# A change to a kernel

A Trainium2 kernel in Tile. Each change is traced through the code before it is run; then its result is given, and at the end why.

## The inputs

From the reference program:

~~~python
kernel_name = 'mk_conv_seq_d2_conv_nhwc256_a2aab9'
def setup_inputs(seed: int = 0):
    np.random.seed(seed)
    _w = jnp.asarray
    def _rec_inputs():
        import jax
        import jax.numpy as jnp
        _gk = jax.random.key(seed)
        x = -0.0002928 + 1 * jax.random.normal(jax.random.fold_in(_gk, 1), (4, 64, 64, 256), jnp.float32)
        return x
    x = _rec_inputs()
    def _L0_conv_setup():
        import jax, jax.numpy as jnp
        import numpy as np
        C = 256
        CQK = C // 8
        key = jax.random.key(seed)
        ks = jax.random.split(key, 8)
        B, H, W = (4, 64, 64)
        inputs = jax.random.normal(ks[0], (B, H, W, C), dtype=jnp.float32)
        s = 1.0 / np.sqrt(C)
        Wq = jax.random.normal(ks[1], (C, CQK), dtype=jnp.float32) * s
        bq = jnp.zeros((CQK,), dtype=jnp.float32)
        Wk = jax.random.normal(ks[2], (C, CQK), dtype=jnp.float32) * s
        bk = jnp.zeros((CQK,), dtype=jnp.float32)
        Wv = jax.random.normal(ks[3], (C, C), dtype=jnp.float32) * s
        bv = jnp.zeros((C,), dtype=jnp.float32)
        gamma = jnp.float32(0.7)
        return {'inputs': inputs, 'Wq': Wq, 'bq': bq, 'Wk': Wk, 'bk': bk, 'Wv': Wv, 'bv': bv, 'gamma': gamma}
    _L0_conv_all = _L0_conv_setup()
    _L0_conv_in = {k: v for k, v in _L0_conv_all.items() if k in ('Wq', 'bq', 'Wk', 'bk', 'Wv', 'bv', 'gamma', )}
    del _L0_conv_all
    def _L1_conv_setup():
        import jax, jax.numpy as jnp
        import numpy as np
        B, H, W, C = (4, 64, 64, 256)
        CQK, CV = (C // 8, C // 2)
        key = jax.random.key(seed)
        ks = jax.random.split(key, 5)
        s = lambda cin: 1.0 / np.sqrt(cin)
        return {'x': jax.random.normal(ks[0], (B, H, W, C), jnp.float32), 'Wf': jax.random.normal(ks[1], (C, CQK), jnp.float32) * s(C), 'bf': jnp.zeros((CQK,), jnp.float32), 'Wg': jax.random.normal(ks[2], (C, CQK), jnp.float32) * s(C), 'bg': jnp.zeros((CQK,), jnp.float32), 'Wh': jax.random.normal(ks[3], (C, CV), jnp.float32) * s(C), 'bh': jnp.zeros((CV,), jnp.float32), 'Wo': jax.random.normal(ks[4], (CV, C), jnp.float32) * s(CV), 'bo': jnp.zeros((C,), jnp.float32)}
    _L1_conv_all = _L1_conv_setup()
    _L1_conv_in = {k: v for k, v in _L1_conv_all.items() if k in ('Wf', 'bf', 'Wg', 'bg', 'Wh', 'bh', 'Wo', 'bo', )}
    del _L1_conv_all
    return {
        "x": x,
        "L0_conv_Wq": _L0_conv_in["Wq"],
        "L0_conv_bq": _L0_conv_in["bq"],
        "L0_conv_Wk": _L0_conv_in["Wk"],
        "L0_conv_bk": _L0_conv_in["bk"],
        "L0_conv_Wv": _L0_conv_in["Wv"],
        "L0_conv_bv": _L0_conv_in["bv"],
        "L0_conv_gamma": _L0_conv_in["gamma"],
        "L1_conv_Wf": _L1_conv_in["Wf"],
        "L1_conv_bf": _L1_conv_in["bf"],
        "L1_conv_Wg": _L1_conv_in["Wg"],
        "L1_conv_bg": _L1_conv_in["bg"],
        "L1_conv_Wh": _L1_conv_in["Wh"],
        "L1_conv_bh": _L1_conv_in["bh"],
        "L1_conv_Wo": _L1_conv_in["Wo"],
        "L1_conv_bo": _L1_conv_in["bo"],
    }
~~~

## The kernel

This version passes the check below. Parts that the changes do not touch are left out, as marked.

~~~python
from contextlib import ExitStack
import concourse.bass as bass
import concourse.tile as tile
from concourse import mybir
from concourse.masks import make_identity
from concourse._compat import with_exitstack
F32 = mybir.dt.float32
F32R = mybir.dt.float32r
I32 = mybir.dt.int32
AF = mybir.ActivationFunctionType
ALU = mybir.AluOpType
AX = mybir.AxisListType
P = 128
QB = 512
QB0 = 256
NT = QB // P
S = 32
DOWN = 2.0**-13
EPS = 2.0**-12
UP = 2.0**12
AHEAD = 3
OUT_AT = "5a 6b 11a 12b 13b 14b"
FIRST_OUT_AT = "2a 3a 5a 5b 5b 6b"
LATE_OUT_AT = "9b 10b 12b"
MOVED_AT = 1
KEEP, AHEAD_OF = 3, 1.0
Q_AHEAD = 6
VALUES_FROM = {7: 7 * 16 + 5, 6: 6 * 16 + 9}
VALUES_AT = [(0, ())] + [(2 * j - 2, (3, 7)) for j in range(1, 6)] + [(10, (1, 5, 9)), (13, (1, 5, 9))]
WIDE = 8
MANUAL_FROM = 8
SEEN_FROM, SEEN_EVERY = 17, 6
SPLIT1 = (0, 2, 4, 6, 8, 10, 12, 14)
MOVED_LAST = (2, 3, 4, 5, 6, 7, 8)
WHOLE_LAST = (12, 14)
MOVED_IMAGE = (2, 3, 5, 6, 8, 9, 11, 12)
MOVED_SUMS = (3, 5, 7, 9, 11, 14)
SUM_MIN, SUM_MAX, VALUE_MAX, GAMMA_MAX = 2.0**-64, 2.0**96, 2.0**16, 2.0**14
def general_path(tc, x, w0, w1, wo, bo, gamma, out):
    nc = tc.nc
    B, N, C = x.shape
    NCC, NB, NI = C // P, N // QB, N // (2 * P)
    D = w0[0].shape[1]
    CV = (w0[4].shape[1], w1[4].shape[1])
    with ExitStack() as ctx:
        const = ctx.enter_context(tc.tile_pool(name="g_const", bufs=1))
        data = ctx.enter_context(tc.tile_pool(name="g_data", bufs=1))
        work = ctx.enter_context(tc.tile_pool(name="g_work", bufs=2))
        ps_st = ctx.enter_context(tc.tile_pool(name="g_ps_st", bufs=2, space=bass.MemoryType.PSUM))
        ps_acc = ctx.enter_context(tc.tile_pool(name="g_ps_acc", bufs=1, space=bass.MemoryType.PSUM))
        ps_side = ctx.enter_context(tc.tile_pool(name="g_ps_side", bufs=2, space=bass.MemoryType.PSUM))
        ident = const.tile([P, P], F32, name="g_ident")
        make_identity(nc, ident)
        ones = const.tile([P, P], F32, name="g_ones")
        nc.vector.memset(ones, 1.0)
        sel = const.tile([P, P], F32, name="g_sel")
        nc.vector.memset(sel, 0.0)
        for g in (D, 64 + D):
            nc.vector.memset(sel[:, g : g + 1], -1.0)
        wq, wk, bq, bk, wv, bv = [], [], [], [], [], []
        for l, (q_w, q_b, k_w, k_b, v_w, v_b) in enumerate((w0, w1)):
            for w_list, b_list, w_dram, b_dram, extra, what in (
                (wq, bq, q_w, q_b, 0.0, "q"),
                (wk, bk, k_w, k_b, 1.0, "k"),
            ):
                w_sb = const.tile([P, NCC, P], F32, name=f"g_w{what}{l}")
                nc.vector.memset(w_sb, 0.0)
                b_sb = const.tile([P, 1], F32, name=f"g_b{what}{l}")
                nc.vector.memset(b_sb, 0.0)
                for g in (0, 64):
                    nc.vector.memset(b_sb[g + D : g + D + 1, :], extra)
                    nc.sync.dma_start(w_sb[:, :, g : g + D], w_dram.rearrange("(c p) d -> p c d", p=P))
                    nc.sync.dma_start(b_sb[g : g + D, :], b_dram.rearrange("(d o) -> d o", o=1))
                w_list.append(w_sb)
                b_list.append(b_sb)
            v_sb = const.tile([P, NCC, CV[l]], F32, name=f"g_wv{l}")
            nc.sync.dma_start(v_sb, v_w.rearrange("(c p) d -> p c d", p=P))
            wv.append(v_sb)
            vb_sb = const.tile([P, CV[l]], F32, name=f"g_bv{l}")
            nc.sync.dma_start(vb_sb, v_b.partition_broadcast(P))
            bv.append(vb_sb)
        wo_sb = const.tile([P, C], F32, name="g_wo")
        nc.sync.dma_start(wo_sb, wo)
        bo_sb = const.tile([P, C], F32, name="g_bo")
        nc.sync.dma_start(bo_sb, bo.partition_broadcast(P))
        gamma_sb = const.tile([P, 1], F32, name="g_gamma")
        nc.sync.dma_start(gamma_sb, gamma.partition_broadcast(P))
        def side_psum(name):
            return ps_side.tile([P, QB], F32, tag="g_side", name=name)
        with tc.For_i(0, B, 1, name="g_images") as b:
            xT = []
            for j in range(NB):
                x_nat = work.tile([P, NT, C], F32, tag="g_x_nat", name=f"g_x_nat_{j}")
                src = x[bass.ds(b, 1), j * QB : (j + 1) * QB, :].rearrange("b (t p) c -> p (b t) c", p=P)
                nc.sync.dma_start(x_nat, src)
                xT.append(data.tile([P, NCC, QB], F32, tag="g_xT", bufs=NB, name=f"g_xT_{j}"))
# ... lines 97 to 101 left out
            for l in range(2):
                q_t, k_t, v_t = [], [], []
                for j in range(NB):
                    for dst, w_sb, b_sb, what in ((q_t, wq[l], bq[l], "q"), (k_t, wk[l], bk[l], "k")):
                        dst.append(data.tile([P, QB], F32, tag=f"g_{what}", bufs=NB, name=f"g_{what}_{l}_{j}"))
# ... lines 107 to 110 left out
                    v_t.append(data.tile([P, NT, CV[l]], F32, tag=f"g_v{l}", bufs=NB, name=f"g_v_{l}_{j}"))
# ... lines 112 to 119 left out
                for j in range(NB):
                    m8 = work.tile([P, NT, NB], F32, tag="g_m8", name=f"g_m8_{l}_{j}")
                    diag = work.tile([P, NT, P], F32, tag="g_diag", name=f"g_diag_{l}_{j}")
                    for t in range(NT):
                        for kb in range(NB):
# ... lines 125 to 128 left out
                            )
                            nc.vector.reduce_max(m8[:, t, kb : kb + 1], ps, axis=AX.X)
                        m = work.tile([P, 1], F32, tag="g_m", name=f"g_m_{l}_{j}_{t}")
                        nc.vector.reduce_max(m, m8[:, t, :], axis=AX.X)
                        nc.vector.tensor_scalar(diag[:, t, :], ident, m, None, ALU.mult)
                    ps = side_psum(f"g_psr_{l}_{j}")
                    nc.tensor.matmul(ps, sel, diag.rearrange("p t q -> p (t q)"), start=True, stop=True)
                    nc.vector.tensor_add(q_t[j], q_t[j], ps)
                    acc = ps_acc.tile([P, NCC, QB], F32, tag="g_acc", name=f"g_acc_{l}_{j}")
                    p_sum = work.tile([P, 2, QB], F32, tag="g_p_sum", name=f"g_p_sum_{l}_{j}")
                    for i in range(NI):
                        st = ps_st.tile([P, 2, QB], F32, tag="g_st", name=f"g_st_{l}_{j}_{i}")
# ... lines 141 to 147 left out
                        p = work.tile([P, 2, QB], F32, tag="g_p", name=f"g_p_{l}_{j}_{i}")
# ... lines 149 to 153 left out
                        for c in range(CV[l] // P):
                            for g in range(2):
                                kt = 2 * i + g
                                nc.tensor.matmul(
# ... lines 158 to 160 left out
                                    start=(kt == 0),
                                    stop=(kt == 2 * NI - 1),
                                )
                    ps = side_psum(f"g_pss_{l}_{j}")
                    for g in range(2):
                        nc.tensor.matmul(ps, ones, p_sum[:, g, :], start=(g == 0), stop=(g == 1))
                    r = work.tile([P, QB], F32, tag="g_r", name=f"g_r_{l}_{j}")
                    nc.vector.reciprocal(r, ps)
                    o_sb = work.tile([P, NCC, QB], F32, tag="g_o", name=f"g_o_{l}_{j}")
                    for c in range(CV[l] // P):
                        nc.vector.tensor_mul(o_sb[:, c, :], acc[:, c, :], r)
                    if l == 0:
                        nc.vector.tensor_scalar(o_sb, o_sb, gamma_sb, None, ALU.mult)
                        nc.vector.tensor_add(xT[j], xT[j], o_sb)
                        continue
                    y = work.tile([P, NT, C], F32, tag="g_y", name=f"g_y_{j}")
# ... lines 177 to 188 left out
def fast_path(ctx: ExitStack, tc: tile.TileContext, x, w0, w1, wo, bo, gamma, out, off):
    nc = tc.nc
    B, N, C = x.shape
    NCC = C // P
    NB = N // QB
    D = w0[0].shape[1]
    CV = (w0[4].shape[1], w1[4].shape[1])
    W = C + 2
    ROW = C + 4
    assert C == 2 * P and CV == (C, P) and D == 32 and N % QB == 0
    G = (4, 2)
    NQ = (N // QB0, N // QB)
    NI = (N // (G[0] * P), N // (G[1] * P))
    NS = QB0 // P
    NH = N // QB0
    split = [[l == 0 or i in SPLIT1 for i in range(NI[l])] for l in range(2)]
    V1 = NI[1] - sum(split[1])
    PER_LAYER = NQ[0] * NI[0]
    PER_IMAGE = 2 * PER_LAYER
    assert NQ[1] * NI[1] == PER_LAYER
    const = ctx.enter_context(tc.tile_pool(name="const", bufs=1))
    data = ctx.enter_context(tc.tile_pool(name="data", bufs=1))
    work = ctx.enter_context(tc.tile_pool(name="work", bufs=2))
    dram = ctx.enter_context(tc.tile_pool(name="dram", bufs=1, space=bass.MemoryType.DRAM))
    ps_main = ctx.enter_context(tc.tile_pool(name="ps_main", bufs=1, space=bass.MemoryType.PSUM))
    ps_side = ctx.enter_context(tc.tile_pool(name="ps_side", bufs=2, space=bass.MemoryType.PSUM))
    turned = {}
    def load_squares(key, tokens):
        t = work.tile([P, NCC, QB0], F32, tag="squares", bufs=2, name="squares_" + "_".join(map(str, key)))
        for c in range(NCC):
            for a in range(P // S):
                ch = c * P + a * S
                nc.sync.dma_start(
                    t[a * S : (a + 1) * S, c, :].rearrange("j (b i) -> j b i", i=S),
                    tokens[:, ch : ch + S].rearrange("(b j) i -> j b i", j=S),
                )
        turned[key] = t
    def load_half(b, h):
        if b < B and h < NH:
            load_squares((b, 0, h), x[b, h * QB0 : (h + 1) * QB0, :])
    rows = {}
    LEAD_BUFS = sum(split[1])
    LEAD = V1 // NS
    def load_first(h):
        if h < NH:
            tiles = []
            for n in range(h * NS, (h + 1) * NS):
                tiles.append(data.tile([P, C], F32, tag="v1", bufs=V1, name=f"x_nat_{n}"))
                nc.sync.dma_start(tiles[-1], x[0, n * P : (n + 1) * P, :])
            rows[0, 0, h] = (tiles, ident)
    ident = work.tile([P, NT, QB0], F32, tag="moved", bufs=1, name="ident")[:, 0, :P]
    for h in range(LEAD):
        load_first(h)
    make_identity(nc, ident)
    ident_dram = dram.tile([P, P], F32, name="ident_dram")
    nc.sync.dma_start(ident_dram, ident)
    ones = const.tile([P, 1], F32, name="ones")
    nc.vector.memset(ones, 1.0)
    quarters = const.tile([P, NT], F32, name="quarters")
    nc.vector.memset(quarters, 0.0)
    for t in range(NT):
        nc.vector.memset(quarters[t * S : (t + 1) * S, t : t + 1], 1.0)
    inverse = const.tile([P, 2, N // P], F32, name="inverse")
    seen_v = const.tile([P, 2, B * NH], F32, name="seen_v")
    down = const.tile([P, 1], F32, name="down")
    nc.vector.memset(down, -DOWN)
    nc.vector.memset(seen_v, 0.0)
    wqk, bqk, wv = [], [], []
    bv1 = const.tile([P, 1], F32, name="bv1")
    gamma_sb = const.tile([P, 1], F32, name="gamma")
    wo_sb = const.tile([P, C], F32, name="wo")
    for l, (q_w, q_b, k_w, k_b, v_w, v_b) in enumerate((w0, w1)):
        queue = (nc.scalar, nc.gpsimd)[l]
        w_sb = work.tile([P, NCC, 2 * D], F32, tag="small", bufs=4, name=f"wqk_whole{l}")
        b_sb = const.tile([P, 1], F32, name=f"bqk{l}")
        for g, w_dram, b_dram in ((0, q_w, q_b), (D, k_w, k_b)):
            queue.dma_start(w_sb[:, :, g : g + D], w_dram.rearrange("(c p) d -> p c d", p=P))
            queue.dma_start(b_sb[2 * D + g : 3 * D + g, :], b_dram.rearrange("(d o) -> d o", o=1))
        w_parts = const.tile([P, NCC, 4 * D], F32R, name=f"wqk{l}")
        high, low = w_parts[:, :, : 2 * D], w_parts[:, :, 2 * D :]
        nc.scalar.copy(high, w_sb)
        nc.vector.tensor_sub(low, w_sb, high.bitcast(F32))
        wqk.append(w_parts)
        bqk.append(b_sb)
        v_sb = const.tile([P, NCC, CV[l]], F32, name=f"wv{l}")
        queue.dma_start(v_sb, v_w.rearrange("(c p) d -> p c d", p=P))
        wv.append(v_sb)
    nc.gpsimd.dma_start(bv1, w1[5].rearrange("(c o) -> c o", o=1))
    nc.gpsimd.dma_start(wo_sb, wo)
    nc.gpsimd.dma_start(gamma_sb, gamma.partition_broadcast(P))
    def side_psum(name):
        return ps_side.tile([P, QB], F32, tag="side", name=name)
    v0 = []
    for j in range(NB):
        forms = {}
        for what, col in (("h", 1.0), ("l", 0.0), ("d", -EPS)):
            t = const.tile([P, NT, ROW], F32R, tag=f"v0{what}_{j}", name=f"v0{what}_{j}")
            nc.vector.memset(t[:, :, C : C + 1].bitcast(F32), col)
            nc.vector.memset(t[:, :, C + 1 : W].bitcast(F32), 0.0)
            forms[what] = t
        v0.append(forms)
    bias = dram.tile([2, C], F32, name="bias")
    def bias_unit():
        rows = work.tile([P, C], F32, tag="small", bufs=4, name="bias_v")
        nc.sync.dma_start(rows, w0[5].partition_broadcast(P))
        nc.vector.tensor_scalar(rows, rows, gamma_sb, None, ALU.mult)
        nc.sync.dma_start(bias[0:1, :], rows[0:1, :])
        wide_bias = work.tile([P, P], F32, tag="small", bufs=4, name="wide_bias")
        nc.vector.memset(wide_bias, 1.0)
        nc.vector.tensor_scalar(wide_bias, wide_bias, bv1, None, ALU.mult)
        ps = side_psum("ps_bias")[:, :C]
        nc.tensor.matmul(ps, wide_bias, wo_sb, start=True, stop=True)
        rows = work.tile([P, C], F32, tag="small", bufs=4, name="bias_o")
        nc.sync.dma_start(rows, bo.partition_broadcast(P))
        nc.vector.tensor_add(rows, rows, ps)
        nc.sync.dma_start(bias[1:2, :], rows[0:1, :])
    xT, x_parts, k_t, v_t, stored = {}, {}, {}, {}, {}
    qk_dram, x1_dram, xT_dram = {}, {}, {}
    q_t, moved_sums, first_p, later_sums, v_whole = {}, {}, [], [], {}
    todo = {}
    now = [-1]
    def put(n, slot, *stages):
        todo.setdefault((n, slot), []).extend(stages)
    def lead_psum(key, name, tag):
        if key < (0, 0, 2 * AHEAD):
            return ps_main.tile([P, QB], F32, tag=tag, name=name)
        return side_psum(name)
    def transpose_stages(b, l, h):
        key = (b, l, h)
        lead = b == l == 0 and h % 2 == 1
        def turn():
            tag = "v1_parts" if lead else "xT"
            xT[key] = data.tile([P, NCC, QB0], F32, tag=tag, bufs=LEAD_BUFS if lead else 1, name=f"xT_{b}_{l}_{h}")
# ... lines 322 to 332 left out
        def cut():
            x_parts[key] = [
                (data if lead else work).tile(
                    [P, NCC, QB0],
                    F32R,
                    tag="v1_parts" if lead else "squares",
                    bufs=LEAD_BUFS if lead else 2,
                    name=f"x{what}_{b}_{l}_{h}",
                )
                for what in "hl"
            ]
            nc.scalar.copy(x_parts[key][0], xT[key])
        def rest():
            nc.vector.tensor_sub(x_parts[key][1], xT[key], x_parts[key][0].bitcast(F32))
            if b == l == 0:
                load_first(h + LEAD)
        return turn, cut, rest
    def qk_stages(b, l, h):
# ... lines 351 to 356 left out
        def multiply():
            t["ps"] = side_psum(f"psqk_{b}_{l}_{h}")[:, :QB0]
            for c in range(NCC):
                for n in range(2):
                    nc.tensor.matmul(
                        t["ps"],
                        wqk[l][:, c, :],
                        x_parts[key][n][:, c, :],
                        start=(c == n == 0),
                        stop=(c == NCC - 1 and n == 1),
                    )
        def take():
            t["parts"] = data.tile(
                [P, QB0],
                F32R,
                tag="v1_parts" if lead else "qk_parts",
                bufs=LEAD_BUFS if lead else 1,
                name=f"qk_parts_{b}_{l}_{h}",
            )
            nc.scalar.copy(t["parts"][bottom, :].bitcast(F32), t["ps"][top, :])
        def add():
            whole = t["parts"][bottom, :].bitcast(F32)
            nc.vector.scalar_tensor_tensor(whole, t["ps"][bottom, :], bqk[l][bottom, :], whole, ALU.add, ALU.add)
        def cut():
            nc.scalar.copy(t["parts"][top, :], t["parts"][bottom, :].bitcast(F32))
        def rest():
            parts = t["parts"]
            nc.vector.tensor_sub(parts[bottom, :], parts[bottom, :].bitcast(F32), parts[top, :].bitcast(F32))
            if part == 0:
                qk_dram[b, l, j] = dram.tile([2, 2, D, QB], F32, name=f"qk_dram_{b}_{l}_{j}")
            nc.sync.dma_start(qk_dram[b, l, j].rearrange("h w d n -> (h w d) n")[:, cols], parts.bitcast(F32))
            if part == 1:
                stored[b, l, j] = now[0]
            if b == l == 0:
                near = parts.rearrange("(h w d) n -> h w d n", h=2, w=2)
                load_k(b, l, j, cols, near)
                if h == 0:
                    load_q(b, l, j, cols, near)
        return multiply, take, add, cut, rest
    def v_stages(b, l, h):
        key = (b, l, h)
        j, part = divmod(h, 2)
        t = {}
        cut_v = split[l][h if l == 1 else 0]
        def multiply():
            t["ps"] = ps = lead_psum(key, f"psv_{b}_{l}_{h}", "pair")[:, : NS * CV[l]].rearrange("p (t c) -> p t c", c=CV[l])
            for n in range(NS):
                for c in range(NCC):
                    nc.tensor.matmul(
                        ps[:, n, :],
                        xT[key][:, c, n * P : (n + 1) * P],
                        wv[l][:, c, :],
                        start=(c == 0),
                        stop=(c == NCC - 1),
                    )
        def look(high, seen):
            ps = side_psum(f"look_{b}_{h}").rearrange("p (t c) -> p t c", c=C)
            nc.scalar.activation(ps, high.bitcast(F32), AF.Abs, accum_out=seen)
        def take():
            ps = t["ps"]
            seen = seen_v[:, l, b * NH + h : b * NH + h + 1]
            if cut_v:
                if l == 0:
                    tiles = slice(part * NS, (part + 1) * NS)
                    t["forms"] = [v0[j][what][:, tiles, :C] for what in ("h", "l", "d")]
                else:
                    v = data.tile([P, 3 * NS, P], F32R, tag="v1_parts", bufs=sum(split[1]), name=f"v_{b}_{h}")
                    t["forms"] = [v[:, n * NS : (n + 1) * NS, :] for n in range(3)]
                    v_t[b, h] = dict(zip("hld", t["forms"]))
                if b == B - 1 and h in WHOLE_LAST and l == 1:
                    v_whole[h] = (
                        const.tile([P, G[1], P], F32, tag=kept_whole, name=f"v_whole_{h}")
                        if h == NH - 2
                        else work.tile([P, G[1], P], F32, tag="moved", bufs=1, name=f"v_whole_{h}")
                    )
                    nc.scalar.copy(v_whole[h], ps)
                nc.scalar.activation(t["forms"][0], ps, AF.Copy, scale=1.0 - DOWN)
                if b == l == 0:
                    put(SEEN_FROM + SEEN_EVERY * h, "b", lambda: look(t["forms"][0], seen))
                else:
                    nc.scalar.activation(t["forms"][1], ps, AF.Abs, accum_out=seen)
            else:
                v_t[b, h] = data.tile([P, G[1], P], F32, tag="v1", bufs=V1, name=f"v_{b}_{h}")
                nc.scalar.copy(v_t[b, h], ps)
                nc.scalar.activation(ps, ps, AF.Abs, accum_out=seen)
        def rest():
            if cut_v:
                high, low, d = t["forms"]
                nc.vector.scalar_tensor_tensor(d, high.bitcast(F32), -1.0 - EPS, t["ps"], ALU.mult, ALU.add)
                nc.vector.scalar_tensor_tensor(low, d.bitcast(F32), UP, high.bitcast(F32), ALU.mult, ALU.add)
        return multiply, take, rest
    def project_stages(b, l, h):
        return transpose_stages(b, l, h), qk_stages(b, l, h), v_stages(b, l, h)
    def load_rows(dst, parts, which, order):
        for n, h in enumerate(order):
            nc.gpsimd.dma_start(dst[n * D : (n + 1) * D, :], parts[h, which])
    def load_q(b, l, j, cols=slice(0, QB), parts=None):
        if (b, l, j) not in q_t:
            q_t[b, l, j] = data.tile([P, QB], F32R, tag="q", bufs=2, name=f"q_{b}_{l}_{j}")
        parts = qk_dram[b, l, j].bitcast(F32R) if parts is None else parts
        load_rows(q_t[b, l, j][:, cols], parts, 0, (0, 0, 1, 1))
    def load_k(b, l, j, cols=slice(0, QB), parts=None):
        if (b, l, j) not in k_t:
            k_t[b, l, j] = data.tile([P, QB], F32R, tag="k", bufs=NB, name=f"k_{b}_{l}_{j}")
        parts = qk_dram[b, l, j].bitcast(F32R) if parts is None else parts
        load_rows(k_t[b, l, j][:, cols], parts, 1, (0, 1, 0, 1))
    def nothing():
        pass
    moved_until, in_slot = [0.0, 0.0], {}
    last_block = B * PER_IMAGE - NI[1]
    free_at = {n: -1.0 for n in range(WIDE)}
    free_at.update({(j, what): -1.0 for j in (NB - 2, NB - 1) for what in "hld"})
    late_slots = [f"v0{what}_{j}" for j in range(NB - 2) for what in "hld"]
    kept_whole, accumulators = late_slots[0], late_slots[1:5]
    free_at.update({tag: -1.0 for tag in late_slots[5:]})
    def wide(name, until, dtype=F32):
        step = now[0] % PER_IMAGE - PER_LAYER
        until_step = until - (now[0] - now[0] % PER_IMAGE) - PER_LAYER
        def may_have(k):
            if isinstance(k, int):
                return True
            if isinstance(k, str):
                return step >= 0 and now[0] // PER_IMAGE == B - 1
            if dtype != F32R or step < 0:
                return False
            return now[0] // PER_IMAGE == B - 1 or until_step < VALUES_FROM[k[0]]
        which = min((k for k in free_at if may_have(k)), key=free_at.get)
        free_at[which] = until
        while any(held is not None and held == in_slot.get(which) for _, _, _, held in later_sums):
            later_sums.pop(0)[2]()
        in_slot[which] = name
        if isinstance(which, str):
            return const.tile([P, NT, QB0], dtype, tag=which, name=name)
        if not isinstance(which, int):
            return v0[which[0]][which[1]][:, :, :C]
        return work.tile([P, NT, QB0], dtype, tag=f"wide{which}", bufs=1, name=name)
    def small(name):
        return work.tile([P, C], F32, tag="small", bufs=4, name=name)
    class Step:
        def __init__(self, b, l, j, i):
            self.n = b * PER_IMAGE + l * PER_LAYER + j * NI[l] + i
            self.b, self.l, self.j, self.i = b, l, j, i
            self.first, self.last = i == 0, i == NI[l] - 1
            self.split = split[l][i]
            self.of_last = self.n >= last_block
            if self.of_last and i in WHOLE_LAST:
                self.split = False
            self.late = b == B - 1 and l == 1
            self.moved = MOVED_LAST if self.of_last else MOVED_IMAGE if self.late else MOVED_SUMS
            self.key = f"{b}_{l}_{j}_{i}"
        def scores(self):
            b, l, j, i = self.b, self.l, self.j, self.i
            n = 2 * QB // G[l]
            q0 = j * n % QB
            index = j * NI[1] + i
            in_pair = index > 0 and index % 2 == 0 if l == 1 else b > 0 and j == i == 0
            tag = "pair" if in_pair else "st"
            st = ps_main.tile([P, G[l], n], F32, tag=tag, name=f"st_{self.key}")
# ... lines 515 to 534 left out
        def move_sum(self):
            b, j, i = self.b, self.j, self.i
            if self.l == 1 and i in self.moved:
                order, both = self.moved.index(i), 1 + self.late
                if order < both:
                    tag = accumulators[2 * (j % 2) + order] if self.late else "moved"
                    pool = const if self.late else work
                    moved_sums[b, j, order] = pool.tile(
                        [P, NT, QB0], F32, tag=tag, bufs=1, name=f"p_sum_moved_{b}_{j}_{order}"
# ... lines 544 to 549 left out
        def cut_low(self):
            if self.split:
                self.low = wide(f"low_{self.key}", self.n + 0.7, F32R)
                nc.vector.tensor_sub(self.low, self.p, self.high.bitcast(F32))
        def cut_both(self):
            if self.split:
                self.d = wide(f"d_{self.key}", self.n + (1.0 if self.l == 0 else 1.9), F32R)
                nc.vector.scalar_tensor_tensor(
                    self.d, self.low.bitcast(F32), -UP, self.high.bitcast(F32), ALU.mult, ALU.add
                )
        def add_up(self, p_sum):
            if self.l == 0 or self.i in self.moved:
                return
            kept = [i for i in range(NI[1]) if i not in self.moved]
            if self.i == kept[0]:
                first_p.append(self.p)
                return
            def issue():
                other = first_p.pop(0) if self.i == kept[1] else p_sum
                nc.vector.tensor_add(p_sum, other, self.p)
            later_sums.append((1.15, self.n + (KEEP if self.n < last_block else 0), issue, f"p_{self.key}"))
        def products_first(self, acc, s, what):
            p, v, which = {
                "h": (self.high, "h", 0), "l": (self.low, "l", 0), "d": (self.d, "d", 1)
            }[what]
            width = C if what == "l" and not self.last else W
            for g in range(G[0]):
# ... lines 577 to 582 left out
                )
        def products_second(self, acc, parts, halves=(slice(0, QB // QB0),), between=None):
            v = v_t[self.b, self.i]
            if self.of_last and self.i in v_whole:
                v = v_whole[self.i]
            last_split = max(i for i in SPLIT1 if not (self.of_last and i in WHOLE_LAST))
            for part in parts:
                p, v_part, which, first, last = {
                    "h": lambda: (self.high, v["h"], 0, self.i == SPLIT1[0], False),
                    "l": lambda: (self.low, v["l"], 0, False, self.i == last_split),
                    "d": lambda: (self.d, v["d"], 1, False, False),
                    "whole": lambda: (self.p, v, 1, self.i == 1, self.last),
                }[part]()
                for cols in halves:
# ... lines 597 to 606 left out
    def out_rows(b, j, s):
        row = j * QB0 + s * P
        return out[b, row : row + P, :]
    def take_first(b, j, acc, o, s):
        o.append(work.tile([P, W], F32, tag="o", name=f"o_{b}_{j}_{s}"))
        nc.scalar.activation(o[s], acc[2 * s][:, :W], AF.Copy, scale=1.0 + EPS)
    def end_first(b, j, acc, o, n_next):
# ... lines 614 to 618 left out
        def residual(s):
            def issue():
                n = j * NS + s
                g = work.tile([P, 1], F32, tag="g", name=f"g_{key}_{s}")
                nc.vector.reciprocal(inverse[:, 0, n : n + 1], o[s][:, C : C + 1])
                nc.vector.tensor_mul(g, inverse[:, 0, n : n + 1], gamma_sb)
                x_new = small(f"x1_{key}_{s}")
                if j == NQ[0] - 1:
                    if s == 0:
                        rows[b, 1, NH - 1] = ([], idents.pop(b))
                    rows[b, 1, NH - 1][0].append(x_new)
                nc.vector.scalar_tensor_tensor(x_new, o[s][:, :C], g, x_old[s], ALU.mult, ALU.add)
                if part == 0 and s == 0:
                    x1_dram[b, jj] = dram.tile([QB, C], F32, name=f"x1_dram_{b}_{jj}")
# ... lines 633 to 637 left out
        if j < NQ[0] - 1:
            put(n_next + 1, "b", residual(0))
            put(n_next + 2, "b", residual(1))
        else:
            put(n_next, "a", residual(0))
            put(n_next, "b", residual(1))
    def take_first_two(b, j, acc):
        o = []
        for h in range(QB // QB0):
            o.append(work.tile([P, W], F32, tag="o", name=f"o_{b}_{j}_{h}"))
            nc.scalar.activation(o[h][:, :QB0], acc[0][:, h * QB0 : (h + 1) * QB0], AF.Copy, scale=1.0 + EPS)
        return o
    def end_second(b, j, acc, p_sum, o, n_next):
        key = f"{b}_{j}"
        sums = [None]
        def add_moved():
            nc.vector.tensor_add(p_sum, p_sum, moved_sums[b, j, 0])
        def fold():
            sums[0] = data.tile([P, QB], F32, tag="xT", bufs=1, name=f"sums_{key}")
            nc.vector.tensor_add(sums[0].rearrange("p (a n) -> p a n", n=QB0), p_sum[:, :NS, :], p_sum[:, NS:, :])
# ... lines 658 to 664 left out
        def store():
            held["dram"] = dram.tile([P, QB], F32, name=f"sums_dram_{key}")
            nc.sync.dma_start(held["dram"], sums[0])
        def gather():
            held["rows"] = data.tile([P, NT, P], F32, tag="xT", bufs=1, name=f"rows_{key}")
            for t in range(NT):
                part = held["dram"][:, t * P : (t + 1) * P].rearrange("(g r) q -> r g q", r=S)
                nc.sync.dma_start(held["rows"][t * S : (t + 1) * S, :, :], part)
        def add_rows():
            rows = held["rows"]
            nc.vector.tensor_add(rows[:, : NT // 2, :], rows[:, : NT // 2, :], rows[:, NT // 2 :, :])
            nc.vector.tensor_add(rows[:, 0, :], rows[:, 0, :], rows[:, 1, :])
        n = j * NT
        def count():
            held["ps"] = ps = side_psum(f"ps_sums_{key}")
            if "rows" in held:
                nc.tensor.matmul(ps[:, :NT], held["rows"][:, 0, :], quarters, start=True, stop=True)
                return
            for t in range(NT):
                nc.tensor.matmul(
                    ps[:, t : t + 1], sums[0][:, t * P : (t + 1) * P], ones[:, :1], start=True, stop=True
                )
        def divide():
            nc.vector.reciprocal(inverse[:, 1, n : n + NT], held["ps"][:, :NT])
        def output(h):
            def multiply():
                held[h] = ps = side_psum(f"pso_{key}_{h}").rearrange("p (s c) -> p s c", c=C)
                for s in range(NS):
                    nc.tensor.matmul(ps[:, s, :], o[h][:, s * P : (s + 1) * P], wo_sb, start=True, stop=True)
            def give():
                for s in range(NS):
                    t = h * NS + s
                    y = small(f"y_{key}_{t}")
                    nc.scalar.activation(y, held[h][:, s, :], AF.Copy, scale=inverse[:, 1, n + t : n + t + 1])
                    row = j * QB + t * P
                    nc.gpsimd.dma_start(out[b, row : row + P, :], y, accum_op=ALU.add)
            return multiply, give
        out_at = OUT_AT if wait and b < B - 1 else LATE_OUT_AT if wait else FIRST_OUT_AT
        if wait:
            put(n_next + MOVED_AT, "b", lambda: later_sums.append((1.15, n_next + 3, add_moved, None)))
            put(n_next + MOVED_AT, "b", lambda: later_sums.append((0.6, n_next + 4, fold, f"p_sum_{b}_{j}")))
        else:
            put(n_next, "b", add_moved)
            put(n_next + 1, "b", fold)
        out_at = out_at.split()
        put_all(n_next, " ".join(out_at[:-3]), (store, gather, add_rows))
        count_at, *outputs_at = [int(at[:-1]) for at in out_at[-3:]]
        put(n_next + count_at, "b", count)
        put(n_next + count_at + 1, "a", divide)
        for h, at in enumerate(outputs_at):
            multiply, give = output(h)
            put(n_next + at, "b", multiply)
            put(n_next + at + 1, "b", give)
    ending = {}
    def load_last_rows():
        ending["x"] = []
        for h in range(QB // QB0):
            t = work.tile([P, NS, C], F32, tag="squares", bufs=2, name=f"x_last_{h}")
            row = N - QB + h * QB0
            nc.sync.dma_start(t, out[B - 1, row : row + QB0, :].rearrange("(s p) c -> p s c", p=P))
            ending["x"] += [t[:, n, :] for n in range(NS)]
    def last_sums(p_sum):
        for p in (steps[-2].p, moved_sums[B - 1, NQ[1] - 1, 0], steps[-1].p):
            nc.vector.tensor_add(p_sum, p_sum, p)
        ending["sums"] = sums = data.tile([P, QB], F32, tag="xT", bufs=1, name="sums_last")
        nc.vector.tensor_add(sums.rearrange("p (a n) -> p a n", n=QB0), p_sum[:, :NS, :], p_sum[:, NS:, :])
    def last_denominators():
        ps = side_psum("ps_last")
        for t in range(NT):
            nc.tensor.matmul(
                ps[:, t : t + 1], ending["sums"][:, t * P : (t + 1) * P], ones[:, :1], start=True, stop=True
            )
        nc.vector.reciprocal(inverse[:, 1, -NT:], ps[:, :NT])
        in_range(inverse[:, 1, -NT:])
        nc.vector.tensor_scalar(low, size, 1.0, None, ALU.is_lt)
    def count_off():
        count = side_psum("count")[:1, :1]
        nc.tensor.matmul(count, ones, low, start=True, stop=True)
        nc.scalar.copy(off, count)
    def last_outputs(acc, o):
        halves = range(QB // QB0)
        ps = [ps_main.tile([P, 2, QB], F32, tag=("st", "pair")[h], name=f"pso_last_{h}") for h in halves]
# ... lines 747 to 758 left out
    def run(stages):
        for u in stages:
            u()
# ... lines 762 to 764 left out
    for h in range(2 * AHEAD):
        run(lead[h][1] + lead[h][2])
        run([u for x in lead[h + 2 : h + 3] for u in x[0]])
    steps = [Step(b, l, j, i) for b in range(B) for l in range(2) for j in range(NQ[l]) for i in range(NI[l])]
    where = {(s.b, s.l, s.j, s.i): n for n, s in enumerate(steps)}
    def put_all(n, at, stages):
        for where, stage in zip(at.split(), stages):
            put(n + int(where[:-1]), where[-1], stage)
    def put_half(n, b, h, at):
        (turn, cut, rest), qk, v = project_stages(b, 1, h)
        load = nothing if h == NH - 1 else lambda: load_squares((b, 1, h), x1_rows(b, h))
        put_all(n, at, (load, turn, cut, rest, qk[0], qk[1], qk[2], qk[3], qk[4], v[0], v[1], v[2]))
    def put_next(n, b, h, at):
        (turn, cut, rest), qk, v = project_stages(b, 0, h)
        def keep():
            turn()
            xT_dram[b, h] = dram.tile([P, NCC, QB0], F32, name=f"xT_dram_{b}_{h}")
            nc.sync.dma_start(xT_dram[b, h], xT[b, 0, h])
        load = lambda: load_half(b, h)
        put_all(n, at, (load, keep, cut, rest, qk[0], qk[1], qk[2], qk[3], qk[4]))
    def put_values(m, b, h):
        v = v_stages(b, 0, h)
        def fetch():
            xT[b, 0, h] = work.tile([P, NCC, QB0], F32, tag="squares", bufs=2, name=f"xT_again_{b}_{h}")
            nc.sync.dma_start(xT[b, 0, h], xT_dram[b, h])
        put(m - 3, "a", fetch)
        put(m, "b", v[0])
        put(m + 1, "a", v[1])
        put(m + 1, "b", v[2])
    idents = {}
    def load_ident(b):
        idents[b] = work.tile([P, P], F32, tag="ident", bufs=1, name=f"ident_{b}")
        nc.sync.dma_start(idents[b], ident_dram)
    def plan(n, b, l, j):
        if l == 0 and j == NQ[0] // 2:
            put(n, "b", lambda: load_ident(b))
        if l == 0 and j >= 1:
            put_half(n, b, j - 1, "3b 5b 5b 6b 7b 8a 8b 8b 9b 8b 9a 11b")
            if b + 1 < B:
                put_next(n, b + 1, j - 1, "0b 1b 1b 2b 3b 4a 4b 4b 5b")
        if l == 1:
            if j == 0:
                put_half(n, b, NH - 1, "2b 3a 3b 4a 5b 6a 6b 6b 7a 7b 8a 8b")
            if b + 1 < B:
                if j == 0:
                    put_next(n, b + 1, NH - 1, "9b 11a 11b 12a 13b 14a 14b 14b 15b")
                else:
                    first, at = VALUES_AT[j]
                    for k, m in enumerate(at):
                        put_values(n + m, b + 1, first + k)
    def x1_rows(b, h):
        jj, part = divmod(h, QB // QB0)
        return x1_dram[b, jj][part * QB0 : (part + 1) * QB0, :]
    steps[0].scores()
    steps[1].scores()
    steps[0].cut_low()
    beyond = Step(B, 0, 0, 0)
    beyond.scores, beyond.split = nothing, False
    keys = [(b, l, j) for b in range(B) for l in range(2) for j in range(NB)][NB:]
    acc, p_sum, o = None, None, []
    tensor_clock, vector_clock = 0.0, 0.0
    put(1, "b", bias_unit)
    size = const.tile([P, 1], F32, name="size")
    low = const.tile([P, 1], F32, name="low")
    def in_range(sums_inverse):
        n = sums_inverse.shape[-1]
        good = small("good")[:, :n]
        nc.vector.tensor_scalar(good, sums_inverse, 1.0 / SUM_MAX, None, ALU.is_ge)
        nc.vector.scalar_tensor_tensor(good, sums_inverse, 1.0 / SUM_MIN, good, ALU.is_le, ALU.mult)
        nc.vector.tensor_reduce(low, good, AX.X, ALU.min)
        nc.vector.tensor_mul(size, size, low)
    def sizes():
        nc.vector.tensor_mul(size, gamma_sb, gamma_sb)
        nc.vector.tensor_scalar(size, size, GAMMA_MAX**2, None, ALU.is_le)
    def seen_values():
        nc.vector.tensor_scalar(seen_v, seen_v, VALUE_MAX, None, ALU.is_le)
        nc.vector.tensor_reduce(low, seen_v, AX.XY, ALU.min)
        nc.vector.tensor_mul(size, size, low)
    put(PER_LAYER - NI[0], "b", sizes)
    for b in range(B):
        put(b * PER_IMAGE + PER_LAYER + 5, "b", lambda: in_range(inverse[:, 0, :]))
        if b < B - 1:
            put((b + 1) * PER_IMAGE + NI[0] + 2, "b", lambda: in_range(inverse[:, 1, :]))
    put(last_block - 5 * NI[1] + 5, "b", seen_values)
    put(last_block + 12, "b", lambda: in_range(inverse[:, 1, :-NT]))
    put(last_block + 10, "b", load_last_rows)
    for n, s in enumerate(steps):
        if s.first:
            plan(n, s.b, s.l, s.j)
    ordered = ExitStack()
    for n, s in enumerate(steps):
        now[0] = n
        b, l, j = s.b, s.l, s.j
        if n == last_block:
            tc.mark_branch_hint_location("in_range", "LikelyTaken", mybir.ALL_ENGINES)
        if n == MANUAL_FROM:
            ordered.enter_context(tc.manual_schedule())
        if s.first:
            o = []
            acc = [ps_main.tile([P, QB], F32, tag=f"acc{a}", name=f"acc{a}_{b}_{l}_{j}") for a in range(2)]
            if l == 0:
                pair = ps_main.tile([P, 2, QB], F32, tag="pair", name=f"acc_pair_{b}_{j}")
                acc += [pair[:, a, :] for a in range(2)]
            if l == 1:
                p_sum = wide(f"p_sum_{b}_{j}", n + NI[1] + MOVED_AT + 2.5)
        if l == 0 and s.i == NI[0] - 3:
            x_res[b, j] = []
            for t in range(NS):
                x_res[b, j].append(small(f"x_res_{b}_{j}_{t}"))
                row = (j * NS + t) * P
                nc.sync.dma_start(x_res[b, j][t], x[b, row : row + P, :])
                nc.sync.dma_start(out_rows(b, j, t), bias[1, :].partition_broadcast(P))
        if l == 0 and s.i == NI[0] - 2:
            for t in range(NS):
                nc.gpsimd.dma_start(x_res[b, j][t], bias[0, :].partition_broadcast(P), accum_op=ALU.add)
        ahead = steps[n + Q_AHEAD] if n + Q_AHEAD < len(steps) else None
        if ahead is not None and ahead.first:
            k = (ahead.b, ahead.l, ahead.j * (QB0, QB)[ahead.l] // QB)
            if k not in q_t:
                load_q(*k)
        if b == l == j == 0 and s.i == 5:
            load_q(0, 0, 0, slice(QB0, QB), qk_dram[0, 0, 0].bitcast(F32R)[:, :, :, QB0:])
        after, later = (steps[n + k] if n + k < len(steps) else beyond for k in (1, 2))
        early = []
        if b == l == j == 0 and s.i + AHEAD < NB:
            early = [project_stages(0, 0, 2 * (s.i + AHEAD) + k) for k in range(2)]
            run([u for x in early for u in x[0]])
        run(todo.pop((n, "a"), []))
        s.move_sum()
        if l == 0:
            s.cut_both()
            after.cut_low()
        else:
            cost = 1.9 if s.split else 2.2
            tensor_clock += cost + 1.7 * (b + 1 < B and s.i in (3, 7)) + 0.86 * (j > 0 and s.i in (13, 14))
            vector_clock = max(vector_clock, tensor_clock - cost)
            s.cut_both()
            after.cut_low()
            vector_clock += 1.15 * (s.split + after.split)
            if n < len(steps) - 2:
                s.add_up(p_sum)
        if l == 1:
# ... lines 907 to 916 left out
            while later_sums and (later_sums[0][1] <= n or vector_clock + later_sums[0][0] <= tensor_clock + AHEAD_OF):
                took, _, issue, _ = later_sums.pop(0)
                issue()
                vector_clock += took
            behind = steps[n - 1] if not s.first and steps[n - 1].split else None
            if s.last and behind:
                behind.products_second(acc, ("d",))
# ... lines 924 to 935 left out
        else:
# ... lines 937 to 946 left out
            if s.last:
                end_first(b, j, acc, o, n + 1)
        over = (min(s.i + 2, NI[l] - 1) + 1) * G[l] // NT if j == NQ[l] - 1 else 0
        while keys and stored.get(keys[0], n + 1) <= n and (keys[0][:2] == (b, l) or keys[0][2] < over):
            load_k(*keys.pop(0))
# ... lines 952 to 954 left out
def tile_two_attention_layers(tc: tile.TileContext, *args):
    nc = tc.nc
    with tc.tile_pool(name="flag", bufs=1) as pool:
        off = pool.tile([1, 1], I32, name="off")
        fast_path(tc, *args, off)
        flag = nc.values_load(off[0:1, 0:1], min_val=0, max_val=4 * P, skip_runtime_bounds_check_because="a count")
        with tc.If(flag < 1, preferred_fallthrough_block=False, label="in_range") as usual:
            pass
        with usual.Else():
            general_path(tc, *args)
_INS = [
# ... lines 966 to 969 left out
def kernel(**inputs):
# ... lines 971 to 975 left out
    for name in _INS:
# ... lines 977 to 980 left out
        a[name] = nc.dram_tensor(f"in_{name}", v.shape, mybir.dt.from_np(v.dtype), kind="ExternalInput").ap()
    shape = inputs["x"].shape
    out = nc.dram_tensor("out", shape, F32, kind="ExternalOutput").ap()
# ... lines 984 to 999 left out
~~~

## The check

Each version is built for the chip and then run in the instruction-level simulator with its race detector on. The run must end, and the outputs must be finite and agree with the reference within bounds. A version can fail by a data race, a semaphore race, a deadlock, NaN or inf, wrong values, a read of memory that it has not written, or a refusal by the build. The simulator fills memory that was never written with NaN and refuses most reads of bytes that still belong to an earlier tile. Tile gives a tile its slot at its first write; tiles of one tag take their slots in the order in which the code first writes them, while other ready work may be reordered; a deadlock over slots is found when the kernel is built.

## Change 1, to the kernel above

~~~diff
--- before.py
+++ after.py
@@ -30,7 +30,7 @@
 WIDE = 8
 MANUAL_FROM = 8
 SEEN_FROM, SEEN_EVERY = 17, 6
-SPLIT1 = (0, 2, 4, 6, 8, 10, 12, 14)
+SPLIT1 = (0, 2, 4, 5, 7, 9, 10, 12, 14)
 MOVED_LAST = (2, 3, 4, 5, 6, 7, 8)
 WHOLE_LAST = (12, 14)
 MOVED_IMAGE = (2, 3, 5, 6, 8, 9, 11, 12)
@@ -249,7 +249,7 @@
     for t in range(NT):
         nc.vector.memset(quarters[t * S : (t + 1) * S, t : t + 1], 1.0)
     inverse = const.tile([P, 2, N // P], F32, name="inverse")
-    seen_v = const.tile([P, 2, B * NH], F32, name="seen_v")
+    seen_v = const.tile([P, 2, NH], F32, name="seen_v")
     down = const.tile([P, 1], F32, name="down")
     nc.vector.memset(down, -DOWN)
     nc.vector.memset(seen_v, 0.0)
@@ -414,7 +414,7 @@
             nc.scalar.activation(ps, high.bitcast(F32), AF.Abs, accum_out=seen)
         def take():
             ps = t["ps"]
-            seen = seen_v[:, l, b * NH + h : b * NH + h + 1]
+            seen = seen_v[:, l, h : h + 1]
             if cut_v:
                 if l == 0:
                     tiles = slice(part * NS, (part + 1) * NS)
@@ -836,16 +836,18 @@
     def sizes():
         nc.vector.tensor_mul(size, gamma_sb, gamma_sb)
         nc.vector.tensor_scalar(size, size, GAMMA_MAX**2, None, ALU.is_le)
-    def seen_values():
-        nc.vector.tensor_scalar(seen_v, seen_v, VALUE_MAX, None, ALU.is_le)
-        nc.vector.tensor_reduce(low, seen_v, AX.XY, ALU.min)
+    def seen_values(l):
+        good = small("good")[:, :NH]
+        nc.vector.tensor_scalar(good, seen_v[:, l, :], VALUE_MAX, None, ALU.is_le)
+        nc.vector.tensor_reduce(low, good, AX.X, ALU.min)
         nc.vector.tensor_mul(size, size, low)
     put(PER_LAYER - NI[0], "b", sizes)
     for b in range(B):
+        put(b * PER_IMAGE + PER_LAYER - 12, "b", lambda: seen_values(0))
         put(b * PER_IMAGE + PER_LAYER + 5, "b", lambda: in_range(inverse[:, 0, :]))
+        put(b * PER_IMAGE + PER_LAYER + NI[1] + 6, "b", lambda: seen_values(1))
         if b < B - 1:
             put((b + 1) * PER_IMAGE + NI[0] + 2, "b", lambda: in_range(inverse[:, 1, :]))
-    put(last_block - 5 * NI[1] + 5, "b", seen_values)
     put(last_block + 12, "b", lambda: in_range(inverse[:, 1, :-NT]))
     put(last_block + 10, "b", load_last_rows)
     for n, s in enumerate(steps):
~~~

### Trace

1. The diff, hunk by hunk.
- `SPLIT1` goes from eight entries to nine: 5, 7, 9 join, 6, 8 leave. This touches `split[1]`, `V1`, `LEAD_BUFS`, `LEAD`, tags `v1` and `v1_parts`, wide slots and matmul flags.
- `seen_v` shrinks from `[P, 2, 64]` to `[P, 2, 16]`.
- `take` uses column `h` instead of `b * NH + h`.
- `seen_values(l)` takes a layer and uses a `small` tile and `AX.X`.
- Its one call at `last_block - 5 * NI[1] + 5` becomes two calls per image.

2. Constants. N=4096 and B=4, so NB=8, NH=16, NQ=(16,8), NI=(8,16), PER_LAYER=128, PER_IMAGE=256. `V1` is 16-9=7 (was 8), `LEAD_BUFS` 9 (was 8), `LEAD` 7//2=3 (was 4).

3. Space: `v1_parts` gains 3072 bytes, `v1` loses 1024, `seen_v` loses 384. In bytes per partition:
- const: `v0` 24×4160=99840; `inverse` 256; `seen_v` 128; five small columns at 32 =160; `wo` 1024; `bqk` 64; `wqk` 2048; `wv` 3072; `size`, `low` 64. Sum 106656.
- data: `v1` 7168, `v1_parts` 27648, `xT` 2048, `qk_parts` 1024, `q` 4096, `k` 16384. Sum 58368.
- work: `squares` 4096, `moved` 4096, `small` 4096, wide 32768, `o` 2×1056=2112, `ident` 512, `g` 64. Sum 47744.
- flag 32.
The total is 212800. The Trainium skill's SBUF page gives about 208 KiB usable on trn2. It fits narrowly, and with the old `seen_v` it would be over. The late slots reuse `v0` tags and add nothing. The general path opens its pools after `fast_path` has returned. A tag that appears only in an omitted line could alter this sum.

4. Does `load_first` starve with seven `v1` slots? Three leads write six tiles. `rest(0)` calls `load_first(3)`: tiles 7 and 8. Tile 8 needs a slot of h=0, whose reader `turn(0)` precedes `rest(0)` in the stage tuple. A middle trip: `rest(7)` loads h=10 while h=8 and h=9 hold four slots; two more make six. The last: `rest(12)` loads h=15, and `if h < NH` stops the later ones. `turn(h)` needs `rows[0, 0, h]`, written by `rest(h-3)`; the printed runs go through whole tuples in order of h. The lead lines 762 to 764 are left out.

5. Does layer 1 fit its values? Unsplit h are 1, 3, 6, 8, 11, 13, 15: seven tiles for seven slots. Split h are nine for nine. All leads are issued by step 4, since `s.i + AHEAD < NB`; layer 1 values begin later. Odd leads take four `v1_parts` tiles each, and nine slots give more room than eight.

6. Matmul groups: the high product starts at `self.i == SPLIT1[0]`, still 0. The whole product starts at i==1, still unsplit, and ends at i=15, also unsplit. `last_split` is 14, or 10 in the last block, where 12 and 14 are whole. `v_whole` still covers exactly 12 and 14. Flags on the accumulators keep their old ends.

7. Adjacent split steps are new: 4 with 5, 9 with 10. Is the `d` product of step 4 lost in step 5? `behind` tests `steps[n - 1].split`, not the current step's `split`. Its use for a non-last step lies in lines 924 to 935, left out.

8. Do wide slots run out? The tightest place is j=7, i=9 or 10, where `VALUES_FROM` has taken back both v0 blocks. At step 9 the tiles with reads still to be issued are p_sum, high9, low9, d9, p10, high10, low10, p11: eight, for `WIDE = 8`. p9 has been read by its cut, and its read in `move_sum` has been issued, because 9 is in `MOVED_SUMS`. p8 may have a pending sum; `while any(held is not None and held == in_slot.get(which)...)` issues that sum before its slot is handed over. d9 has lifetime n+1.9, which covers its product in step 10. At step 10, high9 and low9 are past their last products, and d10 and the tiles of 12 come in. Layer 0 already runs adjacent splits on these eight. The exact place of `scores` and the lifetime of `p` are partly left out, so this count leaves some room for doubt.

9. Borrowed v0 blocks: h=12 is taken after 6·16+9 and h=14 after 7·16+5. `until_step < VALUES_FROM[k[0]]` bounds each loan before the last image, and `VALUES_AT` is unchanged.

10. `seen_v[:, 0, :]` reuse. For b=0 `look` runs at 17+6h, so h=15 is at step 107; the read is at 128-12=116. Image 1 writes column 0 from step 128+16+4=148. A middle image: values of image 2 are written during layer 1 of image 1, up to local step 128+112+10=250, and read at 512+116. The last image reads at 768+116=884. No column is overwritten before its check.

11. `seen_v[:, 1, :]`. h=14 is taken at 120+9=129, h=15 at 128+8=136; the read is at 128+16+6=150. The next image's first write is at 256+8+9=273. For b=3 the read is at 918, before the final flag. The memset fills both layers first.

12. Could `accum_out` add to an older column? The ScalarE activation tables page describes an accumulator output along the free dimension. Even if four images summed, 512 values of order one give some 400 each, about 1600 in all, far below `VALUE_MAX` 65536. The flag stays clear either way.

13. The new `good` tile is `[P, 16]` of a `small` slot, written, reduced and finished inside one closure. Its operands are F32 in SBUF on VectorE; a 2-D input with `AX.X` gives `[P, 1]` in `low`. At step 116 (j=14, i=4), residuals of j=13 ran at i=1 and 2, and the next `x_res` is at i=5, so no pending chain needs the slot first. At 150, `rows` of h=15 were turned at 131, and any `y` is already issued with its DMA. The Vector page warns that same-engine read-after-write is unsafe without a wait; `good`, `low` and `size` are tile operands whose dependencies the framework tracks, and it emits the semaphores.

14. The lambdas pass constants 0 and 1, so loop capture is harmless. `low` is shared with `in_range`, but each closure consumes it before the next one in program order.

15. No fault follows from the printed lines. The riskiest new access is the wide slot rotation around steps 9 and 10 of j=7, closed by the eight-slot count and the forced flush in `wide`; next is the space, closed by the sum in step 3. The forecast is that the run completes with values in bounds.

Verdict before the run: it passes the check (chance of passing: 77 in 100).

### Result

The version read memory that it had not written, or went out of bounds.

~~~text
RuntimeError: Attempt to read data for sbuf tensor size_468 (id: 99) accessed memory that's uninitialized
~~~

## Trying a fix

The message says that a read of the sbuf tensor `size_468`, the `[P, 1]` tile `size`, met memory never written. Its only plain write is in `sizes`, which is put at `PER_LAYER - NI[0]`, step 128 - 8 = 120. The change adds, for b=0, `seen_values(0)` at `PER_LAYER - 12`, step 116. Its last line, `nc.vector.tensor_mul(size, size, low)`, reads `size` four steps early. The old single check, at 1008 - 80 + 5 = 933, came after 120; `in_range` first reads `size` at 133. A repair can run `sizes` before the first check. Put at step 116 above the loop, it stands ahead of the check in that step's list and leaves the new checks alone. Moving the check instead would need later steps for every image. `low` is written before each read, so it has no such slip.

~~~diff
--- before.py
+++ after.py
@@ -842,5 +842,5 @@
         nc.vector.tensor_reduce(low, good, AX.X, ALU.min)
         nc.vector.tensor_mul(size, size, low)
-    put(PER_LAYER - NI[0], "b", sizes)
+    put(PER_LAYER - 12, "b", sizes)
     for b in range(B):
         put(b * PER_IMAGE + PER_LAYER - 12, "b", lambda: seen_values(0))
~~~

`put` extends the list of step 116 with `sizes` before the loop adds `seen_values(0)`, so `size` is set from `gamma_sb`, loaded at the start, and then multiplied. No later write of `size` discards the check, and no space is added. The remaining risk lies in layer 1, which the failed run likely never reached: adjacent split steps 4 with 5 and 9 with 10, whose handling is partly in left-out lines, and their wide slots. Chance of passing: 82 in 100.

The patched version passed the check.

The run confirms the new order: with `sizes` at 116 the version passed in the simulator, with the nine-entry `SPLIT1` in place; it was not run on a chip. The patch cures the fault and gives up nothing of the change. The first try's "Moving the check instead would need later steps for every image" is too strong: only image 0's check precedes `sizes`, and 124 would serve it, before image 1's write at 148.

## Why change 1 failed

The deciding rule is the checker's: a VectorE read of SBUF bytes never written is refused, and scheduling cannot supply the missing first write. Before the change, every reader of the running verdict came after its initialising closure.

By the code, a chip would multiply stale bytes and `sizes` would then overwrite the product. For the test's inputs the output should not change (not run on a chip). But the layer 0 value check of image 0 would be discarded, so values out of range there could stay on the fast path.

The trace in hindsight. Step 10 computed the check's step, and step 13 examined that same step, but only for `small` slots and tracked dependencies. Neither compared it with `put(PER_LAYER - NI[0], "b", sizes)`, an unchanged line printed just above the new `put`. Step 13 assumed that tracking makes `size` safe; tracking orders a read after an earlier write and supplies no write where none precedes. Listing the writers and readers of `size` by step shows the fault before the run.

Step 12's conclusion that the flag stays clear holds for these inputs, but it rests on the size of the values alone and does not ask whether every verdict reaches `size`; that of image 0, layer 0 would not. Step 14 ordered `low` between closures and passed over `size`. Step 15's finding that no fault follows from the printed lines is false: the two `put` lines show this one. The space sum in step 3 recounts correctly, and the build did not refuse the version. The patched version keeps the nine-entry `SPLIT1` and passed, so the doubts of steps 7 and 8 about adjacent split steps showed no fault in this check.

To carry over. When a change adds a closure that updates a running value in place, or moves one to an earlier scheduled step, compute the step of the unchanged closure that initialises that value and check that it comes first. A dependency tracker cannot order a read after a write that is issued later.
